# A change to a kernel

A Trainium2 kernel in raw Bass. Each change is traced through the code before it is run; then its result is given, and at the end why.

## The inputs

From the reference program:

~~~python
kernel_name = 'mk_decoder_postln_d1_seqx_r8_d9b96c'
~~~

The reference program's inputs, by name, type and shape:

~~~text
x: float32 [1, 1024, 128]
ctx_1024: float32 [1, 6404, 128]
L0_attn_U: float32 [128, 32]
L0_xattn_Wq: float32 [128, 128]
L0_xattn_bq: float32 [128]
L0_xattn_Wk: float32 [128, 128]
L0_xattn_bk: float32 [128]
L0_xattn_Wv: float32 [128, 128]
L0_xattn_bv: float32 [128]
L0_xattn_Wo: float32 [128, 128]
L0_xattn_bo: float32 [128]
L0_ffn_clip_x: float32 [1]
L0_ffn_clip_down: float32 [1]
L0_ffn_w_gate: float32 [352, 128]
L0_ffn_w_up: float32 [352, 128]
L0_ffn_w_down: float32 [128, 352]
~~~

## The kernel

This version passes the check below. Parts that the changes do not touch are left out, as marked.

~~~python
import math
from contextlib import ExitStack
import concourse.bass as bass
from concourse import mybir
F32 = mybir.dt.float32
BF16 = mybir.dt.bfloat16
I32 = mybir.dt.int32
ALU = mybir.AluOpType
ACT = mybir.ActivationFunctionType
AX = mybir.AxisListType
P = 128
D = 128
R = 32
T = 1024
TQ = T // P
HQ = 512
S = 6404
NT = -(-S // P)
LAST = S - (NT - 1) * P
CT = 3
NC = NT // CT
CK = CT * P
H = 16
DH = D // H
G = 4
NG = H // G
R2 = 2
G2 = G // R2
KR = 59
W2 = P // R2
K_LOAD = 16 * 3 * R2
Q_LOAD = 16 * 4 * R2
Q_FIRST = 16 * 3 * R2
BU = 3
KS = 4
KP = 6
BPC = CT * G // BU
NP = 8
VPC = 4
AHEAD = 5
V_AHEAD = 2 * VPC
DVE_ROWS = 5
PHASES = NG * (T // HQ)
LAST_UNITS = (CT - 1) * G + 1
LAST_BPC = LAST_UNITS // BU
BPP = (NC - 1) * BPC + LAST_BPC
BLOCKS = PHASES * BPP
I = 352
IT = -(-I // P)
ISPANS = [(P, 0, 2), (I - 2 * P, 2, 3)]
EPS = 1e-5
QMAX = 127.0
ROUND = 1.5 * 2.0 ** 23
SCORE_LIMIT = 60.0
X1_DVE = 5
ROUNDED = 1.0 + 2.0 ** -7
SCALE = float(DH) ** -0.5
LOG2E = math.log2(math.e)
QSCALE = SCALE * LOG2E
EW = 512
EH = EW // 2
E_BLOCK = BPC - 2
E_UNITS = NC - 2
# ... lines 64 to 66 left out
E_MIN = -116.0
E_STEPS = 10
E_TAKEN = 4
assert NT == NC * CT and 2 * BPC == NP and NC % KS == 1 and NG % KS == 0 and LAST <= P // G
assert LAST_UNITS % BU == 0 and LAST_BPC == 3 and BLOCKS % NP == 0
def decoder_layer(nc, x, ctx_in, U, Wq, bq, Wk, bk, Wv, bv, Wo, bo, clip_x, clip_down,
                  w_gate, w_up, w_down, out, score_limit=SCORE_LIMIT):
    stack = ExitStack()
    with stack:
        def sb(name, shape, dt=F32):
            return stack.enter_context(nc.sbuf_tensor(name, shape, dt))
        def sem(name):
            return stack.enter_context(nc.semaphore(name))
        k_parts_dram = nc.dram_tensor("k_parts_dram", [NC, 3, P, CK], BF16, kind="Internal")
        q_parts_dram = nc.dram_tensor("q_parts_dram", [2, 3, P, HQ], BF16, kind="Internal")
        shift_dram = nc.dram_tensor("shift_dram", [2, NG, 3, G, HQ], BF16, kind="Internal")
        ps = stack.enter_context(nc.psum_tensor("ps", [P, 8, 512], F32))
        ACC = [6, 7]
        ident = sb("ident", [P, P])
        ident_bf = sb("ident_bf", [P, P], BF16)
        zeros_bf = sb("zeros_bf", [P, 512], BF16)
# ... lines 88 to 102 left out
        bo_bc = sb("bo_bc", [P, D])
# ... lines 104 to 130 left out
        kq_max = sb("kq_max", [P, 3])
# ... lines 132 to 196 left out
        sig_ready, bo_turned, bv_ready, bo_ready = (
            sem("sig_ready"), sem("bo_turned"), sem("bv_ready"), sem("bo_ready"))
        kq_ready, bound_made = sem("kq_ready"), sem("bound_made")
# ... lines 200 to 212 left out
        scores_done, probs_ready, values_done = sem("scores_done"), sem("probs_ready"), sem("values_done")
# ... lines 214 to 219 left out
        pe_tail, dve_tail, act_tail = sem("pe_tail"), sem("dve_tail"), sem("act_tail")
        out_written = sem("out_written")
        class Chain:
            def __init__(self, engine, semaphore):
                self.engine, self.semaphore, self.count = engine, semaphore, 0
            def step(self, instruction):
                self.count += 1
                instruction.then_inc(self.semaphore, 1)
                self.engine.wait_ge(self.semaphore, self.count)
        x_rows = x.rearrange("a (p j) d -> (a p) j d", j=TQ)
        out_rows = out.rearrange("a (p j) d -> (a p) j d", j=TQ)
        ctx_flat = ctx_in.rearrange("a s d -> (a s) d")
        ctx_rows = ctx_flat[0:(NT - 1) * P, :].rearrange("(p j) d -> p j d", j=NT - 1)
        def row_bc(ap):
            v = ap.rearrange("(a n) -> a n", a=1)
            return bass.AP(v.tensor, v.offset, [[0, P], [1, ap.shape[0]]])
        def e_count(ph, c):
            return ph * E_UNITS + max(c - 1, 0) + 1
        def e_low(ap):
            return ap.bitcast(mybir.dt.int16).rearrange("p (t w) -> p t w", w=2)[:, :, 0]
        def turn_bank(n):
            return 4 if n <= TQ or n % 2 == 0 else 0
        def k_bank(n):
            return 5 if n <= TQ or n % 2 == 0 else 1
        def v_bank(n):
            return 6 if n <= TQ or n % 2 == 0 else 7
        def before(n):
            return n - 1 if n <= TQ else n - 2
        def by_dve(n):
            return n < TQ and n % 2 == 1
        def wait_values_copied(engine, n):
            if by_dve(n):
                engine.wait_ge(v_ready_dve, sum(by_dve(i) for i in range(n + 1)))
            else:
                engine.wait_ge(v_ready_act, sum(not by_dve(i) for i in range(n + 1)))
        block = stack.enter_context(nc.Block())
        def load_k(sp, slot, chunk, group, signal, counter=None, count=None):
            src = k_parts_dram[chunk, 0, group, :]
            rows = P // (NG * R2)
            starts = [[sp.snap(src.offset + n * (P * CK) + r * (rows * CK)) for r in range(R2)]
                      for n in range(3)]
            if counter is not None:
                sp.wait_ge(counter, count)
            for r in range(R2):
                for part, (a, copies) in enumerate(((0, 3), (24, 3), (48, 1))):
# ... lines 265 to 269 left out
        Q_PARTS = ((0, 3), (24, 3), (48, 1), (56, 3))
        def load_q(sp, slot, half, group_rows, group, signal, counter=None, count=None, only=None,
                   shifts=True):
            src = q_parts_dram[half, 0, group_rows, :]
            rows = P // (NG * R2)
            starts = [sp.snap(src.offset + r * (rows * HQ)) for r in range(R2)]
            if counter is not None:
                sp.wait_ge(counter, count)
            for r in range(R2):
                for n, (a, parts) in enumerate(Q_PARTS):
# ... lines 280 to 333 left out
        def general_shift_pe(pe):
            pe.sem_inc(g_scores_done, 1)
            pe.sem_inc(g_turned, 1)
            with pe.Fori(0, 2 * NG) as n:
                with pe.Fori(0, NC) as c:
                    pe.wait_ge(g_q_loaded, n * Q_LOAD + Q_LOAD)
                    pe.wait_ge(g_k_loaded, n * (K_LOAD * NC) + c * K_LOAD + K_LOAD)
                    for k in range(G):
                        a, i = W2 * (k // G2), k % G2
                        pe.wait_ge(g_max_taken, n * (2 * NC * G + 1) + c * (2 * G) + (2 * k + 1))
                        for j in range(4):
                            last = pe.matmul(ps[:, j, 0:CK], q_op[a:a + KR, 0, i, P * j:P * j + P],
                                             k_op[a:a + KR, 1, i, :], start=True, stop=True)
                        last.then_inc(g_scores_done, 1)
                pe.wait_ge(g_max_taken, n * (2 * NC * G + 1) + (2 * NC * G + 1))
                pe.transpose(ps[0:16, 4, 0:P], row_max[:].rearrange("p j k -> p (j k)"), ident[:]
                             ).then_inc(g_turned, 1)
        @block.sync
        def _(sp):
# ... lines 353 to 367 left out
            def store_k(n):
                sp.wait_ge(k_parts_ready, n + 1)
                sp.dma_start(k_parts_dram[n].rearrange("a p t -> p a t"), k_parts[:, n % KP]
                             ).then_inc(k_parts_written[n % KP], 16)
            def store_q(half):
                sp.wait_ge(q_parts_ready[half], 1)
                sp.dma_start(q_parts_dram[half].rearrange("a p t -> p a t"), q_parts[:, half]
                             ).then_inc(q_parts_written[half], 16)
# ... lines 376 to 385 left out
            sp.dma_start(wo_sb[:], Wo).then_inc(wo_loaded, 16)
            sp.dma_start(bo_bc[:], row_bc(bo)).then_inc(wo_loaded, 16)
            sp.dma_start(bv_col[:], bv.rearrange("(p a) -> p a", a=1)).then_inc(wo_loaded, 16)
            sp.wait_ge(zeros_ready, 1)
# ... lines 390 to 413 left out
            def all_written():
                for slot in range(KP):
                    sp.wait_ge(k_parts_written[slot], 16 * len(range(slot, NC, KP)))
# ... lines 417 to 429 left out
                def load(slot, before, chunk, group):
                    load_k(sp, slot, chunk, slice(32 * group, 32 * group + 32), k_loaded[slot],
                           scores_done, before + AHEAD)
# ... lines 433 to 452 left out
        def _(pool):
# ... lines 454 to 480 left out
            def lower_parts(n):
                pool.wait_ge(k_r_ready, n + 1)
                pool.tensor_copy(k_parts[:, n % KP, 1, :], kr[:, n % 4, :]).then_inc(k_mid_ready, 1)
                pool.wait_ge(k_mid_ready, n + 1)
                pool.tensor_tensor(k_parts[:, n % KP, 2, :], kr[:, n % 4, :], k_parts[:, n % KP, 1, :],
                                   ALU.subtract).then_inc(k_parts_ready, 1)
# ... lines 487 to 500 left out
            lower_parts(NC - 1)
            pool.wait_ge(bo_ready, 1)
            pool.wait_ge(x1_dve, 2)
            pool.wait_ge(x1_act, 1)
            pool.tensor_tensor(
                x1_bo[:], x1[:],
                bass.AP(bo_bc[:].tensor, bo_bc[:].offset, [list(bo_bc[:].ap[0]), [0, TQ], [1, D]]),
                ALU.add).then_inc(x1_bo_ready, 1)
            wait_values_copied(pool, NC - 1)
            wait_values_copied(pool, NC - 2)
# ... lines 511 to 515 left out
            def stage(slot, m, tile, head):
                pool.wait_ge(v_ready, 1)
                pool.wait_ge(values_done, m * VPC + VPC)
                pool.tensor_copy(
                    v_op[:, slot].rearrange("p j (h d) -> p j h d", h=G),
                    v_all[:, bass.ds(tile, CT), head:head + G, :]).then_inc(v_staged, 1)
            def powers(ph, c):
                pool.wait_ge(e_step, E_STEPS * (e_count(ph, c) - 1) + 2)
                pool.tensor_scalar(e_pow[:], e_low(e_t[:]), float(2 ** 23), float(EXP2_LEAD),
                                   ALU.mult, ALU.add).then_inc(e_pow_ready, 1)
            for ph in range(PHASES):
                for c in range(NC):
# ... lines 528 to 532 left out
        def _(act):
# ... lines 534 to 548 left out
            def turn_ctx(n):
                act.wait_ge(ctx_turned, n + 1)
                if n >= 3:
                    act.wait_ge(v_projected, n - 2)
                act.activation(ctx_t[:, n % 3, :], ps[:, turn_bank(n), 0:CK], ACT.Copy
                               ).then_inc(ctx_t_ready, 1)
            def first_part(n):
                act.wait_ge(k_projected, n + 1)
                if n == 0:
                    act.wait_ge(bias_ready, 1)
                if n >= KP:
                    act.wait_ge(k_parts_written[n % KP], 16 * (n // KP))
                    act.wait_ge(k_abs_ready, n - KP + 1)
                act.activation(k_parts[:, n % KP, 0, :], ps[:, k_bank(n), 0:CK], ACT.Identity,
                               bias=bias_cols[:, 0:1]).then_inc(k_hi_ready, 1)
            def copy_values(n):
                act.wait_ge(v_projected, n + 1)
                act.activation(v_all[:, n * CT:n * CT + CT, :, 0:DH],
                               ps[:, v_bank(n), 0:CK].rearrange("p (j h d) -> p j h d", j=CT, d=DH),
                               ACT.Copy).then_inc(v_ready_act, 1)
# ... lines 569 to 605 left out
            def first_query_part(half):
                act.wait_ge(q_made, half + 1)
                act.activation(q_parts[:, half, 0, :], ps[:, 2 + half, :], ACT.Identity,
                               bias=bias_cols[:, 1:2]).then_inc(q_hi_ready, 1)
# ... lines 610 to 626 left out
            act.wait_ge(k_parts_ready, NC)
            def exponentials(b, count, columns=BU * 512):
                act.wait_ge(scores_done, count)
                bank = BU * (b % 2)
                act.activation(probs[:, b % NP].rearrange("p u t -> p (u t)")[:, 0:columns],
                               ps[:, bank:bank + BU, :].rearrange("p u t -> p (u t)")[:, 0:columns],
                               ACT.Exp, scale=1.0 / LOG2E).then_inc(probs_ready, 1)
            def shared(s):
                return BU * 512 - EW if s == E_BLOCK else BU * 512
            for ph in range(PHASES):
# ... lines 637 to 641 left out
                with act.Fori(0, E_UNITS // 2) as r:
                    for s in range(2 * BPC, 4 * BPC):
                        exponentials(f + s, r * (2 * BPC) + (f + s + 1 + AHEAD), shared(s % BPC))
                for s in range((NC - 1) * BPC, BPP):
                    exponentials(f + s, f + (s + 1 + AHEAD))
            act.wait_ge(pe_tail, TAIL_ATT_T)
            act.activation(o_t[32 * (NG - 1):P, HQ:T], ps[32 * (NG - 1):P, 1, :], ACT.Copy
                           ).then_inc(act_tail, 1)
            act.preload_act_table(ACT.Sqrt)
            def norm(signal, target):
                act.wait_ge(dve_tail, signal)
                for j in range(DVE_ROWS, TQ):
                    last = act.activation(target[:, j, :], res[:, j, :], ACT.Identity,
                                          scale=rstd[:, j:j + 1], bias=shift[:, j:j + 1])
                return last
            act.wait_ge(dve_tail, TAIL_VAR2)
            act.activation(rstd[:], mean_var[:, :, 1], ACT.Sqrt, bias=eps_col[:]).then_inc(act_tail, 1)
# ... lines 659 to 663 left out
            for rows, a, b in ISPANS:
                for i in range(a, b):
                    act.wait_ge(pe_tail, TAIL_GU + 2 * i)
                    act.wait_ge(dve_tail, TAIL_XQ)
                    bank = 4 * (i % 2)
                    act.activation(silu[0:rows, i, :], ps[0:rows, bank:bank + 2, :], ACT.Silu,
                                   scale=gu_s[0:rows, 0, i:i + 1]).then_inc(act_tail, 1)
            act.preload_act_table(ACT.Sqrt)
# ... lines 672 to 680 left out
        def spread(dve, js):
            for j in js:
                last = dve.bn_stats(stats[:, j, :], res[:, j, :])
            return last
        def moments(dve):
            for j in range(TQ):
                last = dve.bn_aggr(mean_var[:, j, :], stats[:, j, :])
            return last
        def normalise(dve, target, js):
            for j in js:
                last = dve.tensor_scalar(target[:, j, :], res[:, j, :], mean_var[:, j, 0:1],
                                         rstd[:, j:j + 1], ALU.subtract, ALU.mult)
            return last
        @block.vector
        def _(dve):
            chain = Chain(dve, dve_step)
            dve.memset(zeros_bf[:], 0.0).then_inc(zeros_ready, 1)
            for r in range(4):
                dve.memset(minus_sel[R * r:R * r + R, :], -1.0 if r % 2 else 0.0)
# ... lines 700 to 717 left out
            dve.tensor_copy(y_lhs[2 * R:3 * R, HQ:T], ps[2 * R:3 * R, 3, :]).then_inc(y_ready_dve, 1)
            def second_part(n):
                dve.wait_ge(k_hi_ready, n + 1)
                if n >= 4:
                    dve.wait_ge(k_parts_ready, n - 3)
                dve.scalar_tensor_tensor(out=kr[:, n % 4, :], in0=ps[:, k_bank(n), 0:CK],
                                         scalar=bias_cols[:, 0:1], in1=k_parts[:, n % KP, 0, :],
                                         op0=ALU.add, op1=ALU.subtract).then_inc(k_r_ready, 1)
            def absolute(n):
                dve.wait_ge(k_hi_ready, n + 1)
                dve.tensor_reduce(k_abs[:, n:n + 1], k_parts[:, n % KP, 0, :], AX.X, ALU.max,
                                  apply_absolute_value=True).then_inc(k_abs_ready, 1)
            def copy_values(n):
                dve.wait_ge(v_projected, n + 1)
                dve.tensor_copy(v_all[:, n * CT:n * CT + CT, :, 0:DH],
                                ps[:, v_bank(n), 0:CK].rearrange("p (j h d) -> p j h d", j=CT, d=DH)
                                ).then_inc(v_ready_dve, 1)
# ... lines 735 to 737 left out
            def ffn_weights(part):
                if part == 0:
                    dve.wait_ge(ffn_w_loaded, FFN_LOADS)
                    for rows, a, b in ISPANS:
                        dve.tensor_reduce(w_gu_max[0:rows, :, a:b], w_gu[0:rows, :, a:b, :], AX.X, ALU.max,
                                          apply_absolute_value=True)
                    chain.step(dve.tensor_reduce(w_dn_s[:, 0:1], w_dn[:], AX.X, ALU.max,
                                                 apply_absolute_value=True))
                elif part == 1:
                    for rows, a, b in ISPANS:
# ... lines 748 to 757 left out
                elif part == 3:
                    for w, _, _ in each:
                        last = dve.tensor_scalar(w, w, -QMAX - 1.0, ROUND, ALU.max, ALU.add)
                    chain.step(last)
                elif part == 4:
                    for w, _, q in each:
                        last = dve.tensor_scalar(q, w, ROUND, None, ALU.subtract)
                    dve.tensor_scalar(dn_diag[:], ident[:], w_dn_s[:, 1:2], None, ALU.mult)
                    chain.step(last)
                elif part == 5:
# ... lines 768 to 772 left out
            for j in range(TQ):
                second_part(j)
                if j % 2:
                    copy_values(j)
                absolute(j)
                if j:
                    ffn_weights(j - 1)
            chain.step(dve.reciprocal(attn_rden[:], attn_den[:]))
            dve.wait_ge(attn_o_done, 1)
            dve.tensor_copy(o_t[:, HQ:T], ps[:, 3, :]).then_inc(o_t_dve, 1)
            second_part(8)
            def residual(half):
                dve.wait_ge(o_turned, half + 1)
                for j in range(4 * half, 4 * half + 4):
                    last = dve.scalar_tensor_tensor(out=res[:, j, :],
                                                    in0=ps[:, 2 + half, P * (j % 4):P * (j % 4) + P],
                                                    scalar=attn_rden[:, j:j + 1], in1=x_nat[:, j, :],
                                                    op0=ALU.mult, op1=ALU.add)
                last.then_inc(res_ready, 1)
            residual(0)
            residual(1)
            second_part(9)
            dve.wait_ge(res_ready, 2)
            chain.step(spread(dve, range(TQ)))
            moments(dve).then_inc(var_ready, 1)
            dve.wait_ge(std_ready, 1)
            dve.wait_ge(var_ready, 1)
            chain.step(dve.reciprocal(rstd[:], rstd[:]))
            dve.scalar_tensor_tensor(out=shift[:], in0=mean_var[:, :, 0], scalar=-1.0, in1=rstd[:],
                                     op0=ALU.mult, op1=ALU.mult).then_inc(shift_ready, 1)
            normalise(dve, x1, range(4)).then_inc(x1_dve, 1)
            normalise(dve, x1, range(4, X1_DVE)).then_inc(x1_dve, 1)
            second_part(10)
            absolute(8)
            dve.wait_ge(x1_turned, 2)
            dve.tensor_copy(x_t[:, HQ:T], ps[:, 3, :]).then_inc(x1_t_dve, 1)
            second_part(11)
            absolute(9)
            def second_query_part(half):
                dve.wait_ge(q_hi_ready, half + 1)
                dve.scalar_tensor_tensor(out=qr[:, half, :], in0=ps[:, 2 + half, :],
                                         scalar=bias_cols[:, 1:2], in1=q_parts[:, half, 0, :],
                                         op0=ALU.add, op1=ALU.subtract).then_inc(q_r_ready, 1)
            def absolute_query(half):
                dve.wait_ge(q_hi_ready, half + 1)
                return dve.tensor_reduce(q_abs[:, half:half + 1], q_parts[:, half, 0, :], AX.X, ALU.max,
                                         apply_absolute_value=True)
            second_query_part(0)
            dve.wait_ge(q_r_ready, 1)
            dve.tensor_copy(q_parts[:, 0, 1, :], qr[:, 0, :]).then_inc(q_mid_ready, 1)
            dve.wait_ge(q_mid_ready, 1)
            dve.tensor_tensor(q_parts[:, 0, 2, :], qr[:, 0, :], q_parts[:, 0, 1, :], ALU.subtract
                              ).then_inc(q_parts_ready[0], 1)
            second_part(12)
            absolute(10)
            second_query_part(1)
            second_part(13)
            absolute(11)
            absolute(12)
            absolute_query(0)
            second_part(14)
            absolute(13)
            chain.step(absolute_query(1))
            second_part(15)
            absolute(14)
            absolute(15)
            absolute(16)
            dve.wait_ge(k_abs_ready, NC)
            dve.tensor_reduce(kq_max[:, 0:1], k_abs[:], AX.X, ALU.max)
            chain.step(dve.tensor_reduce(kq_max[:, 1:2], q_abs[:], AX.X, ALU.max))
            dve.tensor_tensor(kq_max[:, 2:3], kq_max[:, 0:1], kq_max[:, 1:2], ALU.mult
                              ).then_inc(kq_ready, 1)
            second_part(16)
            dve.wait_ge(bound_made, 1)
            chain.step(dve.tensor_reduce(bound[:, 0:H],
                                         ps[0:1, 2, 0:D].rearrange("p (x d i) -> p x i d", d=DH, i=G2),
                                         AX.X, ALU.add))
            chain.step(dve.tensor_reduce(bound[:, H:H + 1], bound[:, 0:H], AX.X, ALU.max))
            dve.tensor_scalar(flag[:], bound[:, H:H + 1], score_limit * LOG2E / ROUNDED ** 2, None,
                              ALU.is_gt).then_inc(flag_ready, 1)
            dve.wait_ge(bo_turned, 1)
            dve.tensor_tensor(bo_bc[:], bo_bc[:], ps[:, 3, 0:D], ALU.add).then_inc(bo_ready, 1)
            dve.wait_ge(sig_ready, 1)
            chain.step(dve.tensor_scalar(sig[:], sig[:], 1.0, None, ALU.add))
            chain.step(dve.reciprocal(sig[:], sig[:]))
            chain.step(dve.tensor_scalar(sig[:], sig[:], 1.0 / QMAX, None, ALU.mult))
            dve.wait_ge(flag_ready, 1)
            with dve.If(dve.value_load(flag[0:1, 0:1]) > 0):
                general_shift_dve(dve)
            def add_acc(ph):
                dve.wait_ge(values_done, V_AHEAD + VPC * NC * (ph + 1))
                acc_chain.step(dve.tensor_copy(acc_sb[:], ps[:, ACC[0], :]))
                acc_chain.step(dve.tensor_tensor(acc_sb[:], acc_sb[:], ps[:, ACC[1], :], ALU.add))
            acc_chain = Chain(dve, acc_step)
            halves = (slice(0, EH), slice(EH, EW))
            def take(ph, c):
                block = ph * BPP + c * BPC + E_BLOCK
                bank = BU * (block % 2) + BU - 1
                done = E_STEPS * (e_count(ph, c) - 1)
                dve.wait_ge(scores_done, block + 1 + AHEAD)
                for cols in halves:
                    score = ps[:, bank, 512 - EW + cols.start:512 - EW + cols.stop]
                    dve.tensor_scalar(e_t[:, cols], score, E_MIN, ROUND + EXP2_OFF, ALU.max, ALU.add
                                      ).then_inc(e_step, 1)
                for n, cols in enumerate(halves):
                    score = ps[:, bank, 512 - EW + cols.start:512 - EW + cols.stop]
                    dve.wait_ge(e_step, done + n + 1)
                    dve.scalar_tensor_tensor(out=e_f[:, cols], in0=score, scalar=E_MIN,
                                             in1=e_low(e_t[:, cols]), op0=ALU.max, op1=ALU.subtract
                                             ).then_inc(e_step, 1)
            def power(ph, c):
# ... lines 884 to 886 left out
                for n, cols in enumerate(halves):
                    dve.wait_ge(e_step, done + 2 + n + 1)
                    dve.scalar_tensor_tensor(out=e_u[:, cols], in0=e_f[:, cols], scalar=a,
                                             in1=e_f[:, cols], op0=ALU.add, op1=ALU.mult
                                             ).then_inc(e_step, 1)
                for n, cols in enumerate(halves):
                    dve.wait_ge(e_step, done + 4 + n + 1)
                    dve.scalar_tensor_tensor(out=e_f[:, cols], in0=e_u[:, cols], scalar=d,
                                             in1=e_f[:, cols], op0=ALU.add, op1=ALU.mult
                                             ).then_inc(e_step, 1)
                for n, cols in enumerate(halves):
                    dve.wait_ge(e_step, done + 6 + n + 1)
                    dve.wait_ge(e_pow_ready, e_count(ph, c))
                    dve.scalar_tensor_tensor(out=e_f[:, cols], in0=e_f[:, cols], scalar=e,
                                             in1=e_pow[:, cols].bitcast(F32), op0=ALU.add, op1=ALU.mult
                                             ).then_inc(e_step, 1)
                for n, cols in enumerate(halves):
                    dve.wait_ge(e_step, done + 8 + n + 1)
                    dve.scalar_tensor_tensor(
                        out=probs[:, block % NP, BU - 1, 512 - EW + cols.start:512 - EW + cols.stop],
                        in0=e_u[:, cols], scalar=b, in1=e_f[:, cols], op0=ALU.add, op1=ALU.mult
                        ).then_inc(e_probs, 1)
            def turn_acc():
                acc_chain.step(dve.transpose(acc_t[:].rearrange("p n d -> p (n d)"), acc_sb[:]))
                acc_chain.step(dve.reciprocal(att_rden[:], acc_t[:, :, DH]))
                acc_chain.step(dve.tensor_tensor(
                    acc_t[:, :, 0:DH], acc_t[:, :, 0:DH],
                    bass.AP(att_rden[:].tensor, att_rden[:].offset,
                            [list(att_rden[:].ap[0]), [1, HQ // R], [0, DH]]), ALU.mult))
# ... lines 916 to 929 left out
            for b in range(2):
                dve.wait_ge(pe_tail, TAIL_WO[b])
                chain.step(dve.tensor_tensor(res[:, 4 * b:4 * b + 4, :].rearrange("p j d -> p (j d)"),
                                             ps[:, WO_BANKS[b], :],
                                             x1_bo[:, 4 * b:4 * b + 4, :].rearrange("p j d -> p (j d)"),
                                             ALU.add))
                last = spread(dve, range(4 * b, 4 * b + 4))
                if b == 0:
# ... lines 938 to 958 left out
            def norm(std, target):
                dve.wait_ge(act_tail, std)
                chain.step(dve.reciprocal(rstd[:], rstd[:]))
                dve.scalar_tensor_tensor(out=shift[:], in0=mean_var[:, :, 0], scalar=-1.0, in1=rstd[:],
                                         op0=ALU.mult, op1=ALU.mult).then_inc(dve_tail, 1)
                normalise(dve, target, range(DVE_ROWS)).then_inc(dve_tail, 1)
# ... lines 965 to 967 left out
            def global_scale(column, signal):
                dve.wait_ge(pe_tail, signal)
                dve.tensor_reduce(gmax_row[:, column:column + 1], ps[0:1, 2, 0:P], AX.X, ALU.max
                                  ).then_inc(dve_tail, 1)
                dve.wait_ge(pe_tail, signal + 1)
                chain.step(dve.tensor_scalar(act_s[:, 2 * column:2 * column + 1], ps[:, 2, P:P + 1],
                                             sig[:, column:column + 1], None, ALU.mult))
                dve.reciprocal(act_s[:, 2 * column + 1:2 * column + 2],
                               act_s[:, 2 * column:2 * column + 1]).then_inc(dve_tail, 1)
            dve.tensor_reduce(gmax[:, 0:1], x2[:].rearrange("p j d -> p (j d)"), AX.X, ALU.max,
                              apply_absolute_value=True).then_inc(dve_tail, 1)
            global_scale(0, TAIL_MAX2)
            dve.wait_ge(dve_tail, TAIL_S2)
            chain.step(dve.tensor_scalar(x2_t[:, 0:HQ], ps[:, 0, :], act_s[:, 1:2], ROUND, ALU.mult,
                                         ALU.add))
            dve.tensor_scalar(xq_t[:, 0:HQ], x2_t[:, 0:HQ], ROUND, QMAX, ALU.subtract, ALU.min)
            for rows, a, b in ISPANS:
# ... lines 985 to 990 left out
            for rows, a, b in ISPANS:
                for i in range(a, b):
                    dve.wait_ge(pe_tail, TAIL_GU + 2 * i + 1)
                    dve.wait_ge(act_tail, ACT_SILU + i)
                    bank = 4 * (i % 2) + 2
                    dve.scalar_tensor_tensor(
                        out=h_f[0:rows, i, :], in0=ps[0:rows, bank:bank + 2, :].rearrange("p b t -> p (b t)"),
                        scalar=gu_s[0:rows, 1, i:i + 1], in1=silu[0:rows, i, :],
                        op0=ALU.mult, op1=ALU.mult).then_inc(dve_tail, 1)
                    dve.wait_ge(dve_tail, TAIL_GU_FREE + i + 1)
                    last = dve.tensor_reduce(gmax[0:rows, 1 + i:2 + i], h_f[0:rows, i, :], AX.X, ALU.max,
                                             apply_absolute_value=True)
            chain.step(last)
            dve.tensor_reduce(gmax[:, 4:5], gmax[:, 1:1 + IT], AX.X, ALU.max).then_inc(dve_tail, 1)
            global_scale(1, TAIL_MAX3)
            dve.wait_ge(dve_tail, TAIL_S3)
            chain.step(dve.tensor_scalar(h_f[:, 0, :], h_f[:, 0, :], act_s[:, 3:4], ROUND, ALU.mult,
                                         ALU.add))
            for rows, i in ((P, 0), (P, 1), (I - 2 * P, 2)):
                if i:
                    dve.wait_ge(act_tail, ACT_HR + i - 1)
                chain.step(dve.tensor_scalar(hq[0:rows, i, :], h_f[0:rows, i, :], ROUND, QMAX,
                                             ALU.subtract, ALU.min))
                dve.tensor_scalar(hq[0:rows, i, :], hq[0:rows, i, :], -QMAX - 1.0, None, ALU.max
                                  ).then_inc(dve_tail, 1)
            for b in range(2):
                js = slice(4 * b, 4 * b + 4)
                dve.wait_ge(pe_tail, TAIL_DOWN + b)
                chain.step(dve.scalar_tensor_tensor(
                    out=res[:, js, :], in0=ps[:, b, :].rearrange("p (j d) -> p j d", j=4),
                    scalar=act_s[:, 2:3],
                    in1=bass.AP(dn_bc[:].tensor, dn_bc[:].offset, [list(dn_bc[:].ap[0]), [0, 4], [1, D]]),
                    op0=ALU.mult, op1=ALU.mult))
                chain.step(dve.tensor_tensor(res[:, js, :], res[:, js, :], x2[:, js, :], ALU.add))
                last = spread(dve, range(4 * b, 4 * b + 4))
            chain.step(last)
            moments(dve).then_inc(dve_tail, 1)
            norm(ACT_STD3, res)
        @block.tensor
        def _(pe):
            pe.wait_ge(zeros_ready, 1)
            for _ in range(8):
                pe.matmul(ps[:, 7, :], zeros_bf[:, 0:P], zeros_bf[:], start=True, stop=True)
            pe.wait_ge(ident_ready, 1)
            pe.wait_ge(x_loaded, 16)
            for half in range(2):
                for j in range(4 * half, 4 * half + 4):
                    last = pe.transpose(ps[:, half, P * (j % 4):P * (j % 4) + P], x_nat[:, j, :], ident[:])
                last.then_inc(x_turned, 1)
            def turn(n):
                pe.wait_ge(ctx_loaded[n % 4], 16 * (n // 4 + 1) + (16 if n == NC - 1 else 0))
                if n and n != TQ + 1:
                    pe.wait_ge(ctx_t_ready, before(n) + 1)
                for j in range(CT):
                    last = pe.transpose(ps[:, turn_bank(n), P * j:P * j + P], ctx_nat[:, n % 4, j, :],
                                        ident[:])
                last.then_inc(ctx_turned, 1)
            def project_keys(n):
                pe.wait_ge(ctx_t_ready, n + 1)
                if n and n != TQ + 1:
                    pe.wait_ge(k_r_ready, before(n) + 1)
                pe.matmul(ps[:, k_bank(n), 0:CK], wk_turned[:], ctx_t[:, n % 3, :],
                          start=True, stop=True).then_inc(k_projected, 1)
            def project_values(n):
                if n and n != TQ + 1:
                    wait_values_copied(pe, before(n))
                for j in range(CT):
                    last = pe.matmul(ps[:, v_bank(n), P * j:P * j + P],
                                     ctx_t[:, n % 3, P * j:P * j + P], wv_sb[:], start=True, stop=True)
                last.then_inc(v_projected, 1)
            pe.wait_ge(u_loaded, 16)
            for half, ready in ((0, x_t_dve), (1, x_t_act)):
                pe.wait_ge(ready, 1)
                pe.matmul(ps[:, 2 + half, :], u_sb[:].rearrange("p a r -> p (a r)"),
                          x_t[:, HQ * half:HQ * half + HQ], start=True, stop=True).then_inc(y_made, 1)
            turn(0)
            pe.wait_ge(w_turned, 2 * R2)
            pe.transpose(ps[:, 5, 0:2], bias_turned[:], ident[0:2, 0:2]).then_inc(bias_made, 1)
            pe.wait_ge(y_ready_act, 1)
            pe.wait_ge(y_ready_dve, 1)
            pe.wait_ge(y_consts_ready, 1)
            for j in range(TQ):
                a = 2 * R * (j // 4)
                last = pe.matmul(ps[:, 6 + j // 4, j:j + 1], y_rhs[a:a + 2 * R, P * (j % 4):P * (j % 4) + P],
                                 minus_sel[a:a + 2 * R, :], start=True, stop=True)
            last.then_inc(n_made, 1)
            def distances(j):
                if j == TQ // 2:
                    pe.wait_ge(y_ready_dve, 2)
                if j:
                    pe.wait_ge(attn_e_ready, j)
                for half in range(2):
                    a = 2 * R * half
                    last = pe.matmul(ps[:, half, :], y_lhs[a:a + 2 * R, P * j:P * j + P],
                                     y_rhs[a:a + 2 * R, :], start=True, stop=True)
                last.then_inc(dist_done, 1)
            def attend(j):
                pe.wait_ge(attn_e_ready, j + 1)
                if j == 0:
                    pe.wait_ge(y_ready_dve, 2)
                for b in range(2):
                    last = pe.matmul(ps[:, 2 + b, :], x_nat[:, j, :], attn_e[:, j, HQ * b:HQ * b + HQ],
                                     start=(j == 0), stop=(j == TQ - 1), skip_group_check=True)
                if j == TQ - 1:
                    last.then_inc(attn_o_done, 1)
            for j in range(TQ):
# ... lines 1097 to 1100 left out
                if j == 0:
                    pe.wait_ge(neg_n_ready, 1)
                project_values(j)
                turn(j + 1)
                attend(j)
# ... lines 1106 to 1109 left out
            for half in range(2):
                for j in range(4 * half, 4 * half + 4):
                    last = pe.transpose(ps[:, 2 + half, P * (j % 4):P * (j % 4) + P],
                                        o_t[:, P * j:P * j + P], ident[:])
                last.then_inc(o_turned, 1)
            project_values(8)
            for n in range(9, 12):
                turn(n + 1)
                project_keys(n)
                project_values(n)
            turn(13)
            for half in range(2):
# ... lines 1122 to 1124 left out
                for j in range(4 * half, 4 * half + 4):
                    last = pe.transpose(ps[:, 2 + half, P * (j % 4):P * (j % 4) + P], x1[:, j, :], ident[:])
                last.then_inc(x1_turned, 1)
            def project_queries(half, ready):
                pe.wait_ge(ready, 1)
                pe.matmul(ps[:, 2 + half, :], wq_turned[:], x_t[:, HQ * half:HQ * half + HQ],
                          start=True, stop=True).then_inc(q_made, 1)
            project_keys(12)
            pe.wait_ge(w_turned, 3 * R2)
            project_queries(0, x1_t_act)
            turn(14)
            project_queries(1, x1_t_dve)
            project_values(12)
            project_keys(13)
            turn(15)
            project_values(13)
            project_keys(14)
            turn(16)
            project_keys(15)
            project_keys(16)
            project_values(14)
            project_values(15)
            pe.wait_ge(kq_ready, 1)
            pe.transpose(ps[0:1, 2, 0:P], kq_max[:, 2:3], ident[:]).then_inc(bound_made, 1)
            project_values(16)
            pe.wait_ge(bv_ready, 1)
            pe.wait_ge(wo_loaded, 16 * 3)
            pe.wait_ge(q_r_ready, 2)
            pe.matmul(ps[:, 3, 0:D], bv_sq[:], wo_sb[:], start=True, stop=True).then_inc(bo_turned, 1)
            wait_values_copied(pe, NC - 2)
            wait_values_copied(pe, NC - 1)
            pe.wait_ge(consts_ready, 1)
            pe.matmul(ps[:, ACC[0], :], zeros_bf[:, 0:P], zeros_bf[:], start=True, stop=True
                      ).then_inc(values_done, V_AHEAD)
            pe.matmul(ps[:, ACC[1], :], zeros_bf[:, 0:P], zeros_bf[:], start=True, stop=True
                      ).then_inc(scores_done, AHEAD)
            pe.wait_ge(bo_ready, 1)
            pe.wait_ge(flag_ready, 1)
            with pe.If(pe.value_load(flag[0:1, 0:1]) > 0):
                general_shift_pe(pe)
                pe.wait_ge(g_q_loaded, Q_LOAD * (2 * NG + 1))
                pe.wait_ge(g_k_loaded, K_LOAD * (2 * NG * NC + 1))
            pe.wait_ge(k_hi_ready, NC)
            pe.wait_ge(k_r_ready, NC)
            def score(kslot, q, bank, j, k, a):
                i, r = divmod(k, R2)
                return pe.matmul(ps[a:a + P // G, bank, :],
                                 k_op[W2 * r:W2 * r + KR, kslot, i, P * j + a:P * j + a + P // G],
                                 q_op[W2 * r:W2 * r + KR, q, i, :], start=True, stop=True,
                                 skip_group_check=True)
            def scores(kslot, q, ph, last_chunk, s):
                banks = [BU * ((ph * BPP + s) % 2) + u for u in range(BU)]
                packed = last_chunk and s == LAST_BPC - 1
                if packed:
                    for k in range(0, G, R2):
# ... lines 1180 to 1184 left out
                if packed:
                    for k in range(1, G, R2):
                        last = score(kslot, q, banks[BU - 1], CT - 1, k, P // G * k)
                last.then_inc(scores_done, 1)
            def values(slot, first_block, j, last_chunk, count=1, first=False, a=0, b=HQ):
                packed = last_chunk and j == CT - 1
                for k in range(G):
                    block, u = divmod(j * G + (0 if packed else k), BU)
                    for h in range(R2):
                        if packed and h != k // G2:
                            continue
                        last = pe.matmul(ps[32 * k:32 * k + DH + 1, ACC[h], a:b],
                                         v_op[W2 * h:W2 * h + W2, slot, j, (DH + 1) * k:(DH + 1) * (k + 1)],
                                         probs[W2 * h:W2 * h + W2, (first_block + block) % NP, u, a:b],
                                         start=first, stop=True, skip_group_check=True)
                last.then_inc(values_done, count)
            def chunk(ph, c, i=None, reach=0):
                m = ph * NC + c
                q = ph % 2
                f = ph * BPP + c * BPC
                def at(count, step):
                    return count if i is None else pe.to_reg(i * (reach * step) + count)
                def wait(signal, count):
                    if i is not None:
                        pe.wait_ge(consts_ready, 1)
                    pe.wait_ge(signal, count)
                for s in range(LAST_BPC if c == NC - 1 else BPC):
                    if s == 0 and c:
                        wait(e_step, at(E_STEPS * (e_count(ph, c - 1) - 1) + E_TAKEN,
                                        E_STEPS))
                    wait(probs_ready, at(f + s + 1, BPC))
                    scores(m % KS, q, ph, c == NC - 1, s)
                    if s == 2 and m + 1 < PHASES * NC:
                        wait(k_loaded[(m + 1) % KS], at(K_LOAD * ((m + 1) // KS + 1), K_LOAD // KS))
                    if m == 0:
                        continue
                    slot = 1 - m % 2
                    if s == 0:
                        wait(v_staged, at(m, 1))
                    if c == 0:
                        if s < CT:
                            values(slot, f - LAST_BPC, s, True, count=2 if s == 1 else 1)
                    elif c == NC - 1:
                        if s == 2:
                            pe.wait_ge(e_probs, 2 * e_count(ph, c - 1))
                        values(slot, f - BPC, s, False, count=2 if s == 1 else 1)
                    elif c == 1:
                        if s == 1 and ph:
                            pe.wait_ge(acc_step, ACC_STEPS * (ph - 1) + 2)
                        if s == 3:
                            pe.wait_ge(e_probs, 2 * e_count(ph, 0))
                        if s:
                            values(slot, f - BPC, s - 1, False, count=2 if s == 2 else 1, first=s == 1)
                    elif s == 0:
                        values(slot, f - BPC, 0, False)
# ... lines 1240 to 1257 left out
            def project_out(half):
                for st in range(4):
                    j = 4 * half + st
                    last = pe.matmul(ps[:, WO_BANKS[half], P * st:P * st + P],
                                     o_t[:, P * j:P * j + P], wo_sb[:], start=True, stop=True)
                last.then_inc(pe_tail, 1)
            pe.wait_ge(o_written, 16 * G * NG)
# ... lines 1265 to 1267 left out
            for j in range(CT):
                pe.wait_ge(probs_ready, BLOCKS + min(j + 1, 2))
                values((PHASES * NC - 1) % 2, BLOCKS - LAST_BPC, j, True, count=2 if j == 1 else 1)
            pe.wait_ge(acc_step, LAST_ACC)
            for j in range(4):
                last = pe.transpose(ps[:, 0, P * j:P * j + P], acc_sb[:, P * j:P * j + P], ident[:])
            last.then_inc(pe_tail, 1)
            pe.matmul(ps[:, 4, 0:D], ones_sq[:], dn_diag[:], start=True, stop=True).then_inc(pe_tail, 1)
            wt = ps[:, 5, :].bitcast(BF16)
            for rows, a, b in ISPANS:
                for i in range(a, b):
                    for n in range(2):
                        pe.transpose(wt[:, n * 512 + i * P:n * 512 + i * P + rows],
                                     w_gu_q[0:rows, n, i, :], ident_bf[0:rows, 0:rows])
            wt = ps[:, 3, :].bitcast(BF16)
            for rows, a, b in ISPANS:
                for i in range(a, b):
                    last = pe.transpose(wt[0:rows, i * P:i * P + P], w_dn_q[:, i * P:i * P + rows],
                                        ident_bf[:])
            last.then_inc(pe_tail, 1)
            pe.wait_ge(att_ready, PHASES)
            for st in range(4):
                last = pe.matmul(ps[32 * (NG - 1):P, 1, P * st:P * st + P],
                                 last_att[:, st].rearrange("p k d -> p (k d)"), ident[:],
                                 start=True, stop=True)
            last.then_inc(pe_tail, 1)
            pe.wait_ge(act_tail, 1)
            pe.wait_ge(o_written, 16 * G * (PHASES - 1))
            project_out(1)
            pe.wait_ge(dve_tail, TAIL_X2)
            pe.wait_ge(act_tail, ACT_X2)
            for j in range(TQ):
                pe.transpose(ps[:, j // 4, P * (j % 4):P * (j % 4) + P], x2[:, j, :], ident[:])
            def spread_max(column, at, first):
                pe.wait_ge(dve_tail, at)
                pe.transpose(ps[0:1, 2, 0:P], gmax[:, column:column + 1], ident[:]).then_inc(pe_tail, 1)
                pe.wait_ge(dve_tail, at + 1)
                pe.matmul(ps[:, 2, P:P + 1], ones_row[:], gmax_row[:, first:first + 1], start=True,
                          stop=True).then_inc(pe_tail, 1)
            spread_max(0, TAIL_GM2, 0)
            pe.wait_ge(dve_tail, TAIL_XQ)
            for rows, a, b in ISPANS:
                for i in range(a, b):
                    if i >= 2:
                        pe.wait_ge(dve_tail, TAIL_GU_FREE + i - 1)
                    for n in range(2):
                        for half in range(2):
                            last = pe.matmul(ps[0:rows, 4 * (i % 2) + 2 * n + half, :],
                                             w_gu_t[:, n, i * P:i * P + rows],
                                             xq_t[:, HQ * half:HQ * half + HQ], start=True, stop=True)
                        last.then_inc(pe_tail, 1)
            spread_max(4, TAIL_GM3, 1)
            pe.wait_ge(dve_tail, TAIL_HQ + IT - 1)
            for j in range(TQ):
                for rows, a, b in ISPANS:
                    for i in range(a, b):
                        last = pe.matmul(ps[:, j // 4, P * (j % 4):P * (j % 4) + P],
                                         hq[0:rows, i, P * j:P * j + P], w_dn_t[0:rows, i, :],
                                         start=(i == 0), stop=(i == IT - 1))
                if j % 4 == 3:
                    last.then_inc(pe_tail, 1)
W_LOADS = 16 * 5
FFN_LOADS = 16 * 7
ACC_STEPS = 5
LAST_ACC = ACC_STEPS * (PHASES - 1) + 2
TAIL_WO, TAIL_ACC_T, TAIL_ATT_T = (1, 6), 2, 5
TAIL_DN_BC, TAIL_W_T, TAIL_MAX2, TAIL_GU, TAIL_MAX3, TAIL_DOWN = 3, 4, 7, 9, 15, 17
WO_BANKS = [2, 6]
TAIL_VAR2, TAIL_NORM2, TAIL_X2, TAIL_GM2, TAIL_S2, TAIL_XQ = 4, 7, 8, 9, 11, 12
TAIL_GU_FREE = 12
TAIL_GM3, TAIL_S3, TAIL_HQ, TAIL_VAR3, TAIL_NORM3, TAIL_OUT = 16, 18, 19, 22, 23, 24
ACT_STD2, ACT_X2, ACT_XR, ACT_SILU, ACT_HR, ACT_STD3, ACT_OUT = 2, 3, 4, 5, 8, 10, 11
_INS = ['x', 'ctx_1024', 'L0_attn_U', 'L0_xattn_Wq', 'L0_xattn_bq', 'L0_xattn_Wk', 'L0_xattn_bk',
        'L0_xattn_Wv', 'L0_xattn_bv', 'L0_xattn_Wo', 'L0_xattn_bo', 'L0_ffn_clip_x',
        'L0_ffn_clip_down', 'L0_ffn_w_gate', 'L0_ffn_w_up', 'L0_ffn_w_down']
def kernel(**inputs):
# ... lines 1344 to 1349 left out
    for name in _INS:
        a = _np.ascontiguousarray(inputs[name])
        arrays[f"in_{name}_dram"] = a
        args.append(nc.dram_tensor(f"in_{name}_dram", a.shape, _mybir.dt.from_np(a.dtype),
                                   kind="ExternalInput").ap())
    args.append(nc.dram_tensor("out_0_dram", (1, T, D), F32, kind="ExternalOutput").ap())
    decoder_layer(nc, *args)
    r = _run(nc, [arrays], core_ids=[0])
    return r.results[0]["out_0_dram"]
~~~

## The check

Each version is built for the chip and then run in the instruction-level simulator with its race detector on. The run must end, and the outputs must be finite and agree with the reference within bounds. A version can fail by a data race, a semaphore race, a deadlock, NaN or inf, wrong values, a read of memory that it has not written, or a refusal by the build. The simulator fills memory that was never written with NaN and refuses most reads of bytes that still belong to an earlier tile.

## Change 1, to the kernel above

~~~diff
--- before.py
+++ after.py
@@ -808,6 +808,8 @@
             dve.tensor_copy(x_t[:, HQ:T], ps[:, 3, :]).then_inc(x1_t_dve, 1)
             second_part(11)
             absolute(9)
+            absolute(10)
+            absolute(11)
             def second_query_part(half):
                 dve.wait_ge(q_hi_ready, half + 1)
                 dve.scalar_tensor_tensor(out=qr[:, half, :], in0=ps[:, 2 + half, :],
@@ -824,10 +826,8 @@
             dve.tensor_tensor(q_parts[:, 0, 2, :], qr[:, 0, :], q_parts[:, 0, 1, :], ALU.subtract
                               ).then_inc(q_parts_ready[0], 1)
             second_part(12)
-            absolute(10)
             second_query_part(1)
             second_part(13)
-            absolute(11)
             absolute(12)
             absolute_query(0)
             second_part(14)
@@ -842,7 +842,8 @@
             chain.step(dve.tensor_reduce(kq_max[:, 1:2], q_abs[:], AX.X, ALU.max))
             dve.tensor_tensor(kq_max[:, 2:3], kq_max[:, 0:1], kq_max[:, 1:2], ALU.mult
                               ).then_inc(kq_ready, 1)
-            second_part(16)
+            dve.wait_ge(bo_turned, 1)
+            dve.tensor_tensor(bo_bc[:], bo_bc[:], ps[:, 3, 0:D], ALU.add).then_inc(bo_ready, 1)
             dve.wait_ge(bound_made, 1)
             chain.step(dve.tensor_reduce(bound[:, 0:H],
                                          ps[0:1, 2, 0:D].rearrange("p (x d i) -> p x i d", d=DH, i=G2),
@@ -850,8 +851,7 @@
             chain.step(dve.tensor_reduce(bound[:, H:H + 1], bound[:, 0:H], AX.X, ALU.max))
             dve.tensor_scalar(flag[:], bound[:, H:H + 1], score_limit * LOG2E / ROUNDED ** 2, None,
                               ALU.is_gt).then_inc(flag_ready, 1)
-            dve.wait_ge(bo_turned, 1)
-            dve.tensor_tensor(bo_bc[:], bo_bc[:], ps[:, 3, 0:D], ALU.add).then_inc(bo_ready, 1)
+            second_part(16)
             dve.wait_ge(sig_ready, 1)
             chain.step(dve.tensor_scalar(sig[:], sig[:], 1.0, None, ALU.add))
             chain.step(dve.reciprocal(sig[:], sig[:]))
@@ -1028,9 +1028,12 @@
             norm(ACT_STD3, res)
         @block.tensor
         def _(pe):
+            def zeros_into(bank, count=1):
+                for _ in range(count):
+                    last = pe.matmul(ps[:, bank, :], zeros_bf[:, 0:P], zeros_bf[:], start=True, stop=True)
+                return last
             pe.wait_ge(zeros_ready, 1)
-            for _ in range(8):
-                pe.matmul(ps[:, 7, :], zeros_bf[:, 0:P], zeros_bf[:], start=True, stop=True)
+            zeros_into(7, 8)
             pe.wait_ge(ident_ready, 1)
             pe.wait_ge(x_loaded, 16)
             for half in range(2):
@@ -1066,6 +1069,7 @@
             turn(0)
             pe.wait_ge(w_turned, 2 * R2)
             pe.transpose(ps[:, 5, 0:2], bias_turned[:], ident[0:2, 0:2]).then_inc(bias_made, 1)
+            zeros_into(7, 5)
             pe.wait_ge(y_ready_act, 1)
             pe.wait_ge(y_ready_dve, 1)
             pe.wait_ge(y_consts_ready, 1)
@@ -1142,22 +1146,19 @@
             turn(16)
             project_keys(15)
             project_keys(16)
-            project_values(14)
-            project_values(15)
-            pe.wait_ge(kq_ready, 1)
-            pe.transpose(ps[0:1, 2, 0:P], kq_max[:, 2:3], ident[:]).then_inc(bound_made, 1)
-            project_values(16)
             pe.wait_ge(bv_ready, 1)
             pe.wait_ge(wo_loaded, 16 * 3)
             pe.wait_ge(q_r_ready, 2)
             pe.matmul(ps[:, 3, 0:D], bv_sq[:], wo_sb[:], start=True, stop=True).then_inc(bo_turned, 1)
+            project_values(14)
+            project_values(15)
+            zeros_into(0, 3)
+            pe.wait_ge(kq_ready, 1)
+            pe.transpose(ps[0:1, 2, 0:P], kq_max[:, 2:3], ident[:]).then_inc(bound_made, 1)
+            project_values(16)
             wait_values_copied(pe, NC - 2)
-            wait_values_copied(pe, NC - 1)
             pe.wait_ge(consts_ready, 1)
-            pe.matmul(ps[:, ACC[0], :], zeros_bf[:, 0:P], zeros_bf[:], start=True, stop=True
-                      ).then_inc(values_done, V_AHEAD)
-            pe.matmul(ps[:, ACC[1], :], zeros_bf[:, 0:P], zeros_bf[:], start=True, stop=True
-                      ).then_inc(scores_done, AHEAD)
+            zeros_into(ACC[1]).then_inc(scores_done, AHEAD)
             pe.wait_ge(bo_ready, 1)
             pe.wait_ge(flag_ready, 1)
             with pe.If(pe.value_load(flag[0:1, 0:1]) > 0):
@@ -1217,6 +1218,10 @@
                     if s == 2 and m + 1 < PHASES * NC:
                         wait(k_loaded[(m + 1) % KS], at(K_LOAD * ((m + 1) // KS + 1), K_LOAD // KS))
                     if m == 0:
+                        if s == 0:
+                            wait_values_copied(pe, NC - 1)
+                            zeros_into(ACC[0]).then_inc(values_done, V_AHEAD)
+                        zeros_into(ACC[s % 2], 3)
                         continue
                     slot = 1 - m % 2
                     if s == 0:
@@ -1294,6 +1299,7 @@
             pe.wait_ge(act_tail, 1)
             pe.wait_ge(o_written, 16 * G * (PHASES - 1))
             project_out(1)
+            zeros_into(ACC[1], 16)
             pe.wait_ge(dve_tail, TAIL_X2)
             pe.wait_ge(act_tail, ACT_X2)
             for j in range(TQ):
@@ -1305,6 +1311,7 @@
                 pe.matmul(ps[:, 2, P:P + 1], ones_row[:], gmax_row[:, first:first + 1], start=True,
                           stop=True).then_inc(pe_tail, 1)
             spread_max(0, TAIL_GM2, 0)
+            zeros_into(ACC[1], 9)
             pe.wait_ge(dve_tail, TAIL_XQ)
             for rows, a, b in ISPANS:
                 for i in range(a, b):
@@ -1316,7 +1323,10 @@
                                              w_gu_t[:, n, i * P:i * P + rows],
                                              xq_t[:, HQ * half:HQ * half + HQ], start=True, stop=True)
                         last.then_inc(pe_tail, 1)
+            pe.wait_ge(dve_tail, TAIL_GU_FREE + 2)
+            zeros_into(7, 12)
             spread_max(4, TAIL_GM3, 1)
+            zeros_into(7, 16)
             pe.wait_ge(dve_tail, TAIL_HQ + IT - 1)
             for j in range(TQ):
                 for rows, a, b in ISPANS:
~~~

### Trace

1. The hunks in order.
- DVE: `absolute(10)` and `absolute(11)` move ahead of `second_query_part(0)` (`k_abs`, `k_parts` slots 4 and 5, `k_abs_ready`).
- DVE: the `bo_bc` addition (bank 3, `bo_turned`, `bo_ready`) moves ahead of the bound, and `second_part(16)` (bank 5, `kr` slot 0, `k_r_ready`) moves after the flag.
- PE: helper `zeros_into`; the eight start matmuls on bank 7 go through it.
- PE: five zero matmuls on bank 7 after `bias_made`.
- PE: the `bo_turned` matmul (bank 3) moves ahead of `project_values(14)`; three zero matmuls go to bank 0; the `values_done` zeroing of bank 6 and `wait_values_copied(pe, NC - 1)` leave this place.
- PE, chunk 0: that wait and the `values_done` increment come back at `s == 0`, with three zero matmuls per `s` on bank 6 or 7.
- PE tail: zero matmuls on bank 7 at four places, one behind a new wait on `dve_tail`.

2. `absolute(10)` and `absolute(11)` wait for `k_hi_ready` 11 and 12. `second_part(11)`, just ahead, already waits for 12, so no new blocking appears. Does an absolute still run in sequence, so that `k_abs_ready` names the right slot? The calls go 0 to 7, 8, 9, 10, 11, 12, and on to 16, still ascending. ACT's `first_part(16)` waits for `k_abs_ready` 11, which now comes earlier. `k_abs` has its 17 columns before `dve.wait_ge(k_abs_ready, NC)`.

3. `bo_turned` moves up. PE waits for `bv_ready`, for `wo_loaded` 48 and for `q_r_ready` 2, then writes bank 3. Could bank 3 still be read? ACT's `first_query_part(1)` and DVE's `second_query_part(1)` are its readers; the second waits for the first through `q_hi_ready` and then increments `q_r_ready`. Both are covered. Does waiting for `q_r_ready` 2 before `project_values(14)` close a cycle? On DVE the path to it is `second_part(12)` and `second_query_part(1)`, which need keys 12 and queries 1, all issued earlier on PE. The maker of `bv_ready` is in lines left out; its operand `bv_col` comes from `wo_loaded`, and nothing printed ties it to values 14 to 16.

4. DVE's new order: `kq_ready`, wait for `bo_turned`, add, `bo_ready`, wait for `bound_made`. PE issues `bo_turned` before it waits for `kq_ready`, so the two streams agree. DVE reads bank 3 while PE may transpose into bank 2: different banks, no collision. The data in `bo_bc` and `wo_sb` arrived by `wo_loaded` 48, all three DMAs of that semaphore, which PE waited for. Bank 2 for the transpose was last read by query half 0; `kq_ready` follows those reads in DVE's chain and the `q_hi_ready` waits.

5. `second_part(16)` after the flag. Who needs it? Pool's `lower_parts(16)` waits for `k_r_ready` 17, and `k_parts_ready` 17 then releases ACT's `act.wait_ge(k_parts_ready, NC)`. Does the flag need any of that? Backwards: flag, `bound_made`, `kq_ready`, `k_abs_ready` 17, `k_hi_ready` 17. `first_part(16)` needs slot 4 written (chunk 10) and `k_abs_ready` 11. PE's transpose also needs `project_values(15)`, which waits for copy 13. None needs `k_r_ready` 17, so no cycle is shown. `kr` slot 0 is reused after `k_parts_ready` 13, still waited for inside `second_part`.
Bank 5 is read now later than `flag_ready`. Could PE overwrite it? `general_shift_pe` uses banks 0 to 4. The first scores come after `pe.wait_ge(k_r_ready, NC)`, which stands after the If. Bank 5 is safe.

6. `zeros_into(7, 5)` near the start: the preceding users of bank 7 are PE's own warm-up matmuls; the next is the `n_made` matmul for `j` 4 to 7, later on PE. No engine has been told to read bank 7 yet. TensorE's matmuls keep program order, as the Trainium skill's TensorE page states.

7. `zeros_into(0, 3)` before `kq_ready`. `turn_bank(15)` is 0, and `turn_bank(16)` is 4. ACT's `turn_ctx(15)` reads bank 0 and increments `ctx_t_ready` to 16; `project_keys(15)` waited for 16 and `project_keys(16)` for 17. Bank 0 has no reader left, and the next writer is PE itself.

8. The accumulator banks. `v_bank(15)` is 7, `v_bank(16)` is 6. `zeros_into(ACC[1])` writes bank 7 after `wait_values_copied(pe, NC - 2)`, which is copy 15: covered. Bank 6 is now zeroed only in chunk 0, after `wait_values_copied(pe, NC - 1)`, copy 16: covered as well. Operands are unchanged: bf16 `zeros_bf`, 128 columns stationary, 512 moving, one bank out.

9. Does the later `values_done` hang anything? Pool's `stage` for m=0 waits for 4 and m=1 for 8; both are met by the one increment `V_AHEAD` = 8. PE reaches it after `scores` for `s = 0`, whose printed waits include `probs_ready` 1, `k_hi_ready`, `k_r_ready`. The final wait `BLOCKS + 2` shows that `probs_ready` starts two ahead, so block 0 does not wait for its own exponential. `v_staged` is first waited for at m=1. ACT's exponential 0 needs `scores_done` 6 = 5 + 1, which does not need `values_done`. Scores depend on loads and key parts, not on staged values. Some lines of `chunk` and `scores` are left out; the printed ones show no cycle.

10. Four trips of chunk 0: s=0 bank 6, s=1 bank 7, s=2 bank 6, s=3 bank 7, three matmuls each. Could these follow a value matmul and erase it? m=0 issues none, as `continue` shows; the first `values` is at m=1, s=1, with `first=True`. Its rows are 9 in each group of 32, and the other rows stay zero as before. `add_acc(0)` waits for 8 + 4·17 = 76, long after. Scores use banks 0 to 5, so ACT and DVE reads do not meet banks 6 and 7.

11. Tail, 16 matmuls on bank 7 after `project_out(1)`: that wrote bank 6. The last reader of bank 7 is `add_acc`'s second step, and PE waited for `acc_step` `LAST_ACC` = 5·7 + 2 = 37, exactly that step. The nine after `spread_max(0, ...)` stand ahead of the gate and up matmuls, with still no reader of bank 7.

12. After the gate and up matmuls: i=0 uses banks 0 to 3, i=1 banks 4 to 7, i=2 banks 0 to 3. Bank 7 is read only by the `h_f` operation of i=1. `dve_tail` counts 12 at XQ, 13 at i=0, 14 at i=1. The new wait is for `TAIL_GU_FREE + 2` = 14, so the read is complete before `zeros_into(7, 12)`. The last operation on i=2 reads banks 2 and 3, and ACT's i=1 read is of 4 and 5. The 14 does not need anything PE issues afterwards, since the i=1 and i=2 matmuls are already issued. `zeros_into(7, 16)` follows and the down matmuls use banks 0 and 1.

13. Forecast weighed: each new write to PSUM is behind the last read of its bank, and no increment count changed. The riskiest new access is the zeroing of bank 7 after the gate and up matmuls, closed by `pe.wait_ge(dve_tail, TAIL_GU_FREE + 2)`. The remaining doubt is the unseen maker of `bv_ready`. The version should pass.

Verdict before the run: it passes the check (chance of passing: 88 in 100).

### Result

The version passed the check. It also gave the right result on a Trainium2 chip.

## Why change 1 passed

A near version failed with a data race:

~~~text
PsumBankConflict: PSUM bank conflict (core 0): PE WRITE(ps) and the earlier DVE READ(ps) both use PSUM bank 3, partitions 0-31, and nothing orders them: the earlier instruction is DVE instruction #136 and engine PE is only synchronized with DVE instructions through #135.
Prior Instruction I-3052 : DVE TensorTensor wait:S[bo_turned]>=1 out=[dt.float32@bo_bc_set:[[128, 128], [1, 128]]] in=[dt.float32@bo_bc_set:[[128, 128], [1, 128]], dt.float32@ps_set+1536:[[4096, 128], [1, 128]]] op=AluOpType.add  update:S[bo_ready]++1
[cut]
~~~

From that version to this one:

~~~diff
--- before.py
+++ after.py
@@ -843,5 +843,6 @@
             dve.tensor_tensor(kq_max[:, 2:3], kq_max[:, 0:1], kq_max[:, 1:2], ALU.mult
                               ).then_inc(kq_ready, 1)
-            second_part(16)
+            dve.wait_ge(bo_turned, 1)
+            dve.tensor_tensor(bo_bc[:], bo_bc[:], ps[:, 3, 0:D], ALU.add).then_inc(bo_ready, 1)
             dve.wait_ge(bound_made, 1)
             chain.step(dve.tensor_reduce(bound[:, 0:H],
@@ -851,6 +852,5 @@
             dve.tensor_scalar(flag[:], bound[:, H:H + 1], score_limit * LOG2E / ROUNDED ** 2, None,
                               ALU.is_gt).then_inc(flag_ready, 1)
-            dve.wait_ge(bo_turned, 1)
-            dve.tensor_tensor(bo_bc[:], bo_bc[:], ps[:, 3, 0:D], ALU.add).then_inc(bo_ready, 1)
+            second_part(16)
             dve.wait_ge(sig_ready, 1)
             chain.step(dve.tensor_scalar(sig[:], sig[:], 1.0, None, ALU.add))
@@ -1147,4 +1147,8 @@
             project_keys(15)
             project_keys(16)
+            pe.wait_ge(bv_ready, 1)
+            pe.wait_ge(wo_loaded, 16 * 3)
+            pe.wait_ge(q_r_ready, 2)
+            pe.matmul(ps[:, 3, 0:D], bv_sq[:], wo_sb[:], start=True, stop=True).then_inc(bo_turned, 1)
             project_values(14)
             project_values(15)
@@ -1153,11 +1157,8 @@
             pe.transpose(ps[0:1, 2, 0:P], kq_max[:, 2:3], ident[:]).then_inc(bound_made, 1)
             project_values(16)
-            pe.wait_ge(bv_ready, 1)
-            pe.wait_ge(wo_loaded, 16 * 3)
-            pe.wait_ge(q_r_ready, 2)
-            pe.matmul(ps[:, 3, 0:D], bv_sq[:], wo_sb[:], start=True, stop=True).then_inc(bo_turned, 1)
             wait_values_copied(pe, NC - 2)
             pe.wait_ge(consts_ready, 1)
             zeros_into(ACC[1]).then_inc(scores_done, AHEAD)
+            pe.wait_ge(bo_ready, 1)
             pe.wait_ge(flag_ready, 1)
             with pe.If(pe.value_load(flag[0:1, 0:1]) > 0):
~~~

The place that broke in the near version is PSUM bank 3. DVE reads it in `dve.tensor_tensor(bo_bc[:], bo_bc[:], ps[:, 3, 0:D], ALU.add).then_inc(bo_ready, 1)`. PE writes it again later, in odd score blocks (banks 3 to 5) or in `general_shift_pe`.

The near version put that add after the flag and had no `pe.wait_ge(bo_ready, 1)`. `second_part(16)` stood before the bound there, so `k_r_ready` did not cover the add either. The message says that PE knew DVE only through #135 while the add is #136; #135 is likely the `flag_ready` producer. Its printed part does not name the PE writer, which is likely a score matmul.

In this version PE waits for `bo_ready`, which is attached to the reader itself, before the If and the scores. DVE also issues the add before the flag and before `second_part(16)`, so PE's waits for `flag_ready` and `k_r_ready` come from later DVE instructions. Whether `flag_ready` or `k_r_ready` would suffice alone was not run. The kernel before the change had the same `pe.wait_ge(bo_ready, 1)`.

The deciding rule is in the message and in the Trainium skill's PSUM page: two engines on one bank and quadrant must be ordered. Each zero matmul on banks 0, 6 and 7 follows every printed reader of what its bank held before.

The trace in hindsight. The counts recompute: 76 for `add_acc(0)`, 37 for `LAST_ACC`, 14 for the tail wait. 

The trace came close to the deciding place in steps 3 and 4. Step 3 closed the earlier readers of bank 3, and step 4 separated the add from the bank 2 transpose. Neither asked which line holds PE's later bank 3 writes behind the add; `pe.wait_ge(bo_ready, 1)` is never quoted. Step 13 named the bank 7 tail as riskiest instead.

Step 3 rested on the unseen maker of `bv_ready`, and step 9 on the left-out lines of `chunk` and `scores`. The pass settles both for the simulated path.

To carry over. When a PSUM read is moved past the signal that another engine waits for, check that the bank's next writer waits, directly or through another engine's wait, on an increment from that read or from a later compute instruction or drain of the reading engine.
